# A change to a kernel

A Trainium2 kernel in raw Bass. Each change is traced through the code before it is run; then its result is given, and at the end why.

## The inputs

From the reference program:

~~~python
kernel_name = 'mk_prb_d1_jaxref_r8_855086'
_drawn_inputs = setup_inputs
def setup_inputs(seed: int=0):
    np.random.seed(seed)
    _w = jnp.asarray
    def _L0_attn_setup():
        import jax, jax.numpy as jnp
        import numpy as np
        DIM = 128
        NUM_HEADS = 16
        key = jax.random.key(seed)
        k_x, k_qw, k_qb, k_pw, k_pb = jax.random.split(key, 5)
        x = jax.random.normal(k_x, (2, 256, DIM), dtype=jnp.float32)
        s = 1.0 / np.sqrt(DIM)
        qkv_w = jax.random.uniform(k_qw, (3 * DIM, DIM), minval=-s, maxval=s, dtype=jnp.float32)
        qkv_b = jax.random.uniform(k_qb, (3 * DIM,), minval=-s, maxval=s, dtype=jnp.float32)
        proj_w = jax.random.uniform(k_pw, (DIM, DIM), minval=-s, maxval=s, dtype=jnp.float32)
        proj_b = jax.random.uniform(k_pb, (DIM,), minval=-s, maxval=s, dtype=jnp.float32)
        return {'x': x, 'qkv_w': qkv_w, 'qkv_b': qkv_b, 'proj_w': proj_w, 'proj_b': proj_b}
    _L0_attn_in = _L0_attn_setup()
    def _L0_ffn_setup():
        import jax, jax.numpy as jnp
        import numpy as np
        B, T, D, H, E, TOPK = (2, 256, 128, 512, 8, 2)
        def sq_relu(x):
            return jnp.square(jax.nn.relu(x))
        key = jax.random.key(seed)
        ks = jax.random.split(key, 6)
        s = 0.02
        return {'x': jax.random.normal(ks[0], (B, T, D), dtype=jnp.float32), 'W_router': jax.random.normal(ks[1], (D, E), dtype=jnp.float32) * s, 'W_up': jax.random.normal(ks[2], (E, D, H), dtype=jnp.float32) * s, 'W_down': jax.random.normal(ks[3], (E, H, D), dtype=jnp.float32) * s, 'W_sh_up': jax.random.normal(ks[4], (D, H), dtype=jnp.float32) * s, 'W_sh_down': jax.random.normal(ks[5], (H, D), dtype=jnp.float32) * s}
    _L0_ffn_in = _L0_ffn_setup()
    _d = {'L0_attn_x': _L0_attn_in['x'], 'L0_attn_qkv_w': _L0_attn_in['qkv_w'], 'L0_attn_qkv_b': _L0_attn_in['qkv_b'], 'L0_attn_proj_w': _L0_attn_in['proj_w'], 'L0_attn_proj_b': _L0_attn_in['proj_b'], 'L0_ffn_W_router': _L0_ffn_in['W_router'], 'L0_ffn_W_up': _L0_ffn_in['W_up'], 'L0_ffn_W_down': _L0_ffn_in['W_down'], 'L0_ffn_W_sh_up': _L0_ffn_in['W_sh_up'], 'L0_ffn_W_sh_down': _L0_ffn_in['W_sh_down']}
    _x0 = _d['L0_attn_x']
    _d['L0_attn_x'] = jax.random.normal(jax.random.fold_in(jax.random.key(seed), 1), (16, 256, 128), dtype=_x0.dtype)
    del _x0
    return _d
def setup_inputs(seed=0):
    import zlib
    import numpy as np
    out = dict(_drawn_inputs(seed))
    spreads = {}
    factors = {'L0_ffn_W_router': 3.229, 'L0_ffn_W_up': 3.105, 'L0_ffn_W_down': 2.84}
    for name, (base, spread) in spreads.items():
        noise = np.random.default_rng([zlib.crc32(name.encode()), seed]).standard_normal(out[name].shape)
        drawn = base * np.exp(spread * noise) if base else spread * noise
        out[name] = jnp.asarray(drawn.astype(out[name].dtype))
    for name, factor in factors.items():
        out[name] = (out[name] * factor).astype(out[name].dtype)
    return out
~~~

## The kernel

This version passes the check below. Parts that the changes do not touch are left out, as marked.

~~~python
from contextlib import ExitStack
import concourse.bass as bass
from concourse import mybir
F32 = mybir.dt.float32
F32R = mybir.dt.float32r
I32 = mybir.dt.int32
ALU = mybir.AluOpType
ACT = mybir.ActivationFunctionType
AX_X = mybir.AxisListType.X
P = 128
B, T, D = 16, 256, 128
NH, HD = 16, 8
GROUPS, LANES = 4, 4
TT = T // P
TILES = B * TT
E, H = 8, 512
HC = H // P
FFNS = E + 1
# ... lines 19 to 21 left out
VW = HD + 1
CHUNK = 4
PART = [8, 16, 24]
QLO, KLO = 1, 2
NU = 16
NC = 2
# ... lines 28 to 34 stand in the diff
        def sb(name, shape, dt=F32):
            return ctx.enter_context(nc.sbuf_tensor(name, shape, dt))
        def bank(name):
            return ctx.enter_context(nc.psum_tensor(name, [P, 512], F32))
        def sem(name):
            return ctx.enter_context(nc.semaphore(name))
        X = sb("X", [P, TILES, D])
        xTh = sb("xTh", [P, B * T], F32R)
        xTl = sb("xTl", [P, B * T], F32R)
        Uh = sb("Uh", [P, FFNS, H], F32R)
        Ul = sb("Ul", [P, FFNS, H], F32R)
        Dn = sb("Dn", [P, FFNS, HC, D])
        Wqh = sb("Wqh", [P, 2, GROUPS, P], F32R)
        Wql = sb("Wql", [P, 2, GROUPS, P], F32R)
        wsh = sb("wsh", [P, 3 * D], F32R)
        wsl = sb("wsl", [P, 3 * D], F32R)
        Wp = sb("Wp", [P, D])
        Wr = sb("Wr", [P, E])
        ident = sb("ident", [P, P])
        bias = sb("bias", [P, 20])
        BVP = sb("BVP", [P, 2 * D])
# ... lines 56 to 70 left out
        ys = sb("ys", [P, 2, D])
        G = sb("G", [P, 2, 2 * TT, D])
        xch = sb("xch", [P, 2, T], F32R)
        xcl = sb("xcl", [P, 2, T], F32R)
        xr = sb("xr", [P, 2, TT * D])
        Qd = sb("Qd", [P, GROUPS, T], F32R)
        tmp = sb("tmp", [P, 2, 2, T], F32R)
# ... lines 78 to 80 left out
        PT = sb("PT", [P, 4, 512])
        Mx = sb("Mx", [P, 2, TT, LANES, 2])
        NM = sb("NM", [8, 2, T], F32R)
        OS = sb("OS", [P, 2, 2, T])
        rs = sb("rs", [P, 2, 2 * TT * LANES])
        AN = sb("AN", [P, TT, D])
        AT = sb("AT", [P, T])
        R = sb("R", [P, 2 * T])
        hT = sb("hT", [P, HC, T])
        rows = PT[0:1].rearrange("p a b -> p (a b)")
        ust = OS[:].rearrange("p a b c -> p a (b c)")
        sel = G[:, 0, 0:2, :]
        wst = G[:, 1].rearrange("p a d -> p (a d)")[:, 0:3 * D]
        rr = PT[:, 0:2, :]
        hr = PT[:, 2:4, :].rearrange("p r (c m) -> p r c m", c=HC)
        xs = R[:].rearrange("p (k d) -> p k d", k=4)
        def table(k):
            w = TILES * E
            return Dn[:, LATE:].rearrange("p e c d -> p (e c d)")[:, k * w:k * w + w].rearrange("p (t e) -> p t e", e=E)
# ... lines 100 to 108 stand in the diff
        s_uh = sem("s_uh")
        s_ul = sem("s_ul")
        s_dn = sem("s_dn")
# ... lines 112 to 119 left out
        s_bias = sem("s_bias")
# ... lines 121 to 132 left out
        s_cntr = sem("s_cntr")
        s_tex = sem("s_tex")
        s_pos = sem("s_pos")
        s_scat = [sem("s_scat0"), sem("s_scat1")]
        s_xs = [sem(f"s_xs{c}") for c in range(4)]
        s_xt = sem("s_xt")
# ... lines 139 to 145 left out
        s_ys = sem("s_ys")
# ... lines 147 to 154 left out
        s_s = sem("s_s")
        s_pv = sem("s_pv")
        s_tr = sem("s_tr")
        s_ant = sem("s_ant")
        s_y = sem("s_y")
        s_mt = sem("s_mt")
# ... lines 161 to 166 left out
        s_nm = sem("s_nm")
        s_os = sem("s_os")
        s_at = sem("s_at")
        s_r = sem("s_r")
        s_mx = sem("s_mx")
        s_qk01 = sem("s_qk01")
        s_qk23 = sem("s_qk23")
        s_v = sem("s_v")
        s_rs = sem("s_rs")
        s_nrm = sem("s_nrm")
# ... lines 177 to 179 left out
        s_cmb = sem("s_cmb")
        s_res = sem("s_res")
        s_qb01 = sem("s_qb01")
        s_qb23 = sem("s_qb23")
        s_nmA = sem("s_nmA")
        s_nmB = sem("s_nmB")
        s_out = sem("s_out")
        def wait(eng, s, n):
            if not (isinstance(n, int) and n <= 0):
                eng.wait_ge(s, n)
        def batches(body, eng, after=None, routed=None):
# ... lines 191 to 214 left out
        def finals(b):
            return FINAL.get(b, ()) if isinstance(b, int) else ((b - (ROUTED_AT + 1), 4),)
        block = ctx.enter_context(nc.Block())
        @block.sync
        def _(sp):
# ... lines 220 to 230 left out
            sp.dma_start(Dn[:, 0], w_sdown.rearrange("(c p) d -> p c d", p=P)).then_inc(s_dn0, 16)
            sp.wait_ge(s_qz, 1)
            zero = Qb[:].bitcast(F32).rearrange("p a b c d -> p (a b c d)")[:, 0:NT * D // 2]
            half = NT * P // 2
# ... lines 235 to 237 left out
            sp.wait_ge(s_zero, 32)
            for e in range(LATE - 1):
                sp.dma_start(Dn[:, e + 1], w_down[e].rearrange("(c p) d -> p c d", p=P)).then_inc(s_dn, 16)
            def residual(b, r):
                sp.dma_start(xr[:, r, :].rearrange("p (t d) -> p t d", t=TT),
                             xv[:, bass.ds(b * TT, TT), :]).then_inc(s_xrl[r], 16)
            def spread(n, r, done):
                for q in range(LANES):
                    sp.dma_start(Qb[32 * q:32 * q + 32, r, 2 * n:2 * n + 2, q, :].bitcast(F32),
                                 Qd[32 * q:32 * q + 32, 2 * n:2 * n + 2, :].bitcast(F32)).then_inc(done, 16)
            def maxima(n, r, done):
                for q in range(LANES):
# ... lines 250 to 271 stand in the diff
            def store(c):
                sp.wait_ge(s_fin, c + 1)
                sp.dma_start(ov[:, bass.ds(c * TT, TT), :], X[:, bass.ds(c * TT, TT), :]).then_inc(s_out, 16)
            def routed():
                sp.wait_ge(s_scat[0], 16 * TILES)
                sp.wait_ge(s_scat[1], 16 * TILES)
                sp.wait_ge(s_h, (ROUTED_AT + 2) * NC)
                for j in range(4):
                    sp.dma_start(xs[:, j, :], slots[j * P:j * P + P]).then_inc(s_xs[j], 16)
# ... lines 281 to 292 stand in the diff
                    sp.wait_ge(s_tex, 2)
                    for e in range(LATE - 1, E):
                        sp.dma_start(Dn[:, e + 1], w_down[e].rearrange("(c p) d -> p c d", p=P)).then_inc(s_dn, 16)
            batches(body, sp, after=after, routed=routed)
            store(15)
            sp.wait_ge(s_out, 16 * B)
        @block.gpsimd
        def _(pool):
            nc.gpsimd.memset(ident[:], 0.0).then_inc(s_id, 1)
# ... lines 302 to 322 left out
            def add_bias(b, r):
                pool.wait_ge(s_xrl[r], 16 * (b // 2 + 1))
                x2 = xr[:, r, :].rearrange("p (t d) -> p t d", t=TT)
                nc.gpsimd.tensor_tensor(x2, x2, BVP[:, D:].unsqueeze(1).to_broadcast([P, TT, D]),
                                        ALU.add).then_inc(s_xrb, 1)
            def dispatch(tiles):
                for t in tiles:
# ... lines 330 to 332 left out
                    for k in range(2):
                        pool.indirect_dma_start(
                            out=slots, out_offset=bass.IndirectOffsetOnAxis(ap=pos[:, k, t:t + 1], axis=0),
                            in_=X[:, t, :], in_offset=None).then_inc(s_scat[r], 16)
# ... lines 337 to 347 left out
            pool.wait_ge(s_bias, 1)
            shares = {3: range(4, 8), 4: range(8, 16), 5: range(16, 24), 6: range(24, 32)}
            for b in range(B):
                if b >= 2:
                    pool.wait_ge(s_up, (b - 1) * NC)
                fetch(b, b % 2)
                if b == 3:
# ... lines 355 to 361 stand in the diff
                if b == 9:
                    pool.wait_ge(s_yst[0], 8 * NT)
                    pool.wait_ge(s_yst[1], 8 * NT)
                    collect(0)
# ... lines 366 to 371 stand in the diff
                    add_bias(B - 1, 1)
        @block.scalar
        def _(act):
            for e in range(FFNS):
                act.wait_ge(s_u[e % 2], 16 * (e // 2 + 1))
                nc.scalar.activation(Uh[:, e, :], ust[:, e % 2, :], ACT.Copy).then_inc(s_uh, 1)
            act.wait_ge(s_stat, 1)
            nc.scalar.activation(nrm[:, 1, :], nrm[:, 0, :], ACT.Sqrt).then_inc(s_sq, 1)
            for c in range(8):
                act.wait_ge(s_xnT, c + 1)
                nc.scalar.activation(xTh[:, 512 * c:512 * c + 512], sbank[c % 2][:], ACT.Copy).then_inc(s_hi, 1)
            act.wait_ge(s_lg, 1)
            nc.scalar.activation(table(0).rearrange("p t e -> p (t e)"), tbank[0][:, 0:TILES * E], ACT.Exp,
                                 scale=-1.0).then_inc(s_sig, 1)
            def ffn(b, k):
                if k in FILL and FILL[k][0] == "up":
# ... lines 388 to 434 stand in the diff
                r = c % 2
                if within(s, 0):
                    act.wait_ge(s_xt, s + 1)
                    wait(act, s_hu, s - 1)
                    nc.scalar.activation(xrh[:, r, :], sbank[0][:, 0:P], ACT.Copy).then_inc(s_xh, 1)
# ... lines 440 to 446 stand in the diff
        def _(dve):
            chain = [0]
            def link(ins):
                chain[0] += 1
                ins.then_inc(s_dve, 1)
                dve.wait_ge(s_dve, chain[0])
# ... lines 453 to 475 left out
            nc.vector.memset(rows[0:1, 1792:1920], 1.0).then_inc(s_rows, 1)
# ... lines 477 to 486 left out
            nc.vector.tensor_scalar(nrm[:, 0, :], mv[:, :, 1], EPS, None, ALU.add).then_inc(s_stat, 1)
            for e in range(FFNS):
                dve.wait_ge(s_uh, e + 1)
                nc.vector.tensor_tensor(Ul[:, e, :], ust[:, e % 2, :], Uh[:, e, :].bitcast(F32), ALU.subtract).then_inc(s_ul, 1)
            dve.wait_ge(s_sq, 1)
            link(nc.vector.reciprocal(nrm[:, 2, :], nrm[:, 1, :]))
            link(nc.vector.tensor_tensor(nrm[:, 3, :], nrm[:, 2, :], nrm[:, 2, :], ALU.mult))
            link(nc.vector.tensor_tensor(nrm[:, 3, :], nrm[:, 3, :], nrm[:, 0, :], ALU.mult))
# ... lines 495 to 505 stand in the diff
                nc.vector.tensor_tensor(xTl[:, cols], sbank[c % 2][:], xTh[:, cols].bitcast(F32),
                                        ALU.subtract).then_inc(s_lo, 1)
# ... lines 508 to 515 left out
            Xf = X[:].rearrange("p t d -> p (t d)")
            def bc(ap):
                return ap.unsqueeze(2).to_broadcast([P, TILES, E])
            def choose():
# ... lines 520 to 537 left out
                nc.vector.tensor_tensor(table(5), table(1), table(2), ALU.add).then_inc(s_M, 1)
                link(nc.vector.tensor_tensor(rm[:, 2, :], rm[:, 0, :], rm[:, 1, :], ALU.add))
                link(nc.vector.tensor_scalar(rm[:, 2, :], rm[:, 2, :], 1e-6, None, ALU.add))
                link(nc.vector.reciprocal(rm[:, 3, :], rm[:, 2, :]))
                for k in range(2):
                    link(nc.vector.tensor_tensor(rm[:, k, :], rm[:, k, :], rm[:, 3, :], ALU.mult))
            def place():
                dve.wait_ge(s_cnt, 1)
# ... lines 546 to 553 stand in the diff
                while step < TILES:
                    nc.vector.tensor_copy(o[:, 0:step], a[:, 0:step])
                    link(nc.vector.tensor_tensor(o[:, step:], a[:, step:], a[:, 0:TILES - step], ALU.add))
                    a, o = o, (tmp_ if o is run else run)
                    step *= 2
                cmp = at.rearrange("p t e -> p (t e)").rearrange("p (e t) -> p e t", e=E)
# ... lines 560 to 585 left out
            def ffn(b, k, q):
                if k not in FILL:
                    return
                kind, n = FILL[k]
                if kind == "up":
                    dve.wait_ge(s_r, b * NC + n + 1)
                    wait(dve, s_dwn, b)
                    nc.vector.tensor_tensor(hT[:, 2 * n:2 * n + 2, :].rearrange("p c m -> p (c m)"), R[:], R[:],
                                            ALU.mult).then_inc(s_h, 1)
                else:
# ... lines 596 to 602 stand in the diff
                    wait(dve, (s_qb01, s_qb23)[n], 64 * b)
# ... lines 604 to 616 stand in the diff
                    AN[:, :, 64 * n:64 * n + 64].rearrange("p q (h d) -> p q h d", d=HD), m[:, :, :, 0:8],
                    rs[:, n, :].rearrange("p (q h) -> p q h", q=TT).unsqueeze(3).to_broadcast([P, TT, 8, HD]),
# ... lines 619 to 660 stand in the diff
                for k in range(2):
                    for t in range(TT):
                        o = Xf[:, bass.ds((c * TT + t) * D, D)]
                        w = rm[:, k, bass.ds(c * TT + t, 1)]
                        ins = nc.vector.scalar_tensor_tensor(out=o, in0=G[:, q, k * TT + t, :], scalar=w, in1=o,
                                                             op0=ALU.mult, op1=ALU.add)
                        if k == 0:
                            ins.then_inc(s_f0, 1)
                    if k == 0:
                        dve.wait_ge(s_f0, (c + 1) * TT)
                ins.then_inc(s_fin, 1)
# ... lines 672 to 676 left out
            def step(s, i, c):
# ... lines 678 to 682 left out
                if within(s, 1):
                    dve.wait_ge(s_hu, s)
                    wait(dve, s_ht, s - 2)
                    nc.vector.tensor_scalar(rr[:, 1 - r, :], tbank[1 - r][:], 0.0, None, ALU.max).then_inc(s_rr, 1)
# ... lines 687 to 693 stand in the diff
        def _(pe):
            pe.wait_ge(s_rows, 1)
            one = rows[0:1, 1792:1793]
# ... lines 697 to 706 stand in the diff
                pe.wait_ge(s_xn, c + 1)
                if c >= 2:
                    pe.wait_ge(s_lo, c - 1)
                for t in range(CHUNK):
                    ins = nc.tensor.transpose(sbank[c % 2][:, t * P:t * P + P], X[:, CHUNK * c + t, :], ident[:])
                ins.then_inc(s_xnT, 1)
            def three(o, lh, ll, rh, rl):
                nc.tensor.matmul(o, lh, rl, start=True, stop=False)
                nc.tensor.matmul(o, ll, rh, start=False, stop=False)
                return nc.tensor.matmul(o, lh, rh, start=False, stop=True)
# ... lines 717 to 726 left out
            pe.wait_ge(s_bias, 1)
# ... lines 728 to 733 left out
            def count():
                pe.wait_ge(s_M, 1)
# ... lines 736 to 742 stand in the diff
                if k not in FILL:
                    return
# ... lines 745 to 781 stand in the diff
                for j in range(SLOTS):
                    if A:
                        if j == 0:
                            pe.wait_ge(s_nmA, 64 * (b + 1))
                        if j == 4:
                            pe.wait_ge(s_nmB, 64 * (b + 1))
                        for u in (2 * j, 2 * j + 1):
                            g, kt, half = u // 4, (u // 2) % 2, u % 2
                            wait(pe, s_e, b * NU + u - 1)
                            nc.tensor.matmul(tbank[u % 2][:], Kd[:, r, g, kt * P:kt * P + P],
# ... lines 792 to 827 stand in the diff
                                pe.wait_ge(s_qb01, 64 * (b + 2))
                            if h == 8:
                                pe.wait_ge(s_qk23, 2 * (b + 1) + 2)
                                pe.wait_ge(s_qb23, 64 * (b + 2))
                            wait(pe, s_mx, (b + 1) * NU + h - 1)
                            for t in range(TT):
                                ins = nc.tensor.matmul(sbank[h % 2][:, t * T:t * T + T],
# ... lines 835 to 886 stand in the diff
                        if j == 0:
                            pe.wait_ge(s_v, b + 1)
                            wait(pe, s_os, 2 * b)
                        if j == 4:
                            pe.wait_ge(s_os, 2 * b + 1)
                        for q in range(LANES):
                            ins = nc.tensor.matmul(obank[32 * q:32 * q + 32, (g % 2) * T:(g % 2) * T + T],
                                                   V[:, r, kt, (4 * g + q) * VW:(4 * g + q) * VW + 32],
# ... lines 895 to 900 stand in the diff
            Dnf = Dn[:].rearrange("p e c d -> p (e c d)")
            def step(s, i, c):
                r = c % 2
                if within(s, 0):
                    pe.wait_ge(s_xs[c % 4], i * 16 + (c // 4 + 1) * 16)
                    wait(pe, s_xl, s)
                    nc.tensor.transpose(sbank[0][:, 0:P], xs[:, c % 4, :], ident[:]).then_inc(s_xt, 1)
                if within(s, 3):
                    j, q = s - 3, 1 - r
                    e = expert(j)
# ... lines 911 to 917 stand in the diff
                    j = s - 2
# ... lines 919 to 925 stand in the diff
                    e = expert(j)
                    pe.wait_ge(s_xl, j + 1)
                    wait(pe, s_rr, j - 1)
                    cols = bass.ds((e + 1) * H, H)
                    three(tbank[q][:], xrh[:, q, :], xrl[:, q, :], Uhf[:, cols], Ulf[:, cols]).then_inc(s_hu, 1)
# ... lines 931 to 937 stand in the diff
                pe.wait_ge(s_ul, FFNS)
                pe.wait_ge(s_dn, 16 * E)
                steps(step, pe)
                pe.wait_ge(s_ys, NT)
            batches(body, pe, after=lambda b: count() if b == 0 else None, routed=routed)
def kernel(L0_attn_x, L0_attn_qkv_w, L0_attn_qkv_b, L0_attn_proj_w, L0_attn_proj_b, L0_ffn_W_router,
# ... lines 944 to 957 left out
    slots = nc.dram_tensor("slots", (NT * P, D), F32, kind="Internal").ap()
# ... lines 959 to 961 left out
~~~

## The check

Each version is built for the chip and then run in the instruction-level simulator with its race detector on. The run must end, and the outputs must be finite and agree with the reference within bounds. A version can fail by a data race, a semaphore race, a deadlock, NaN or inf, wrong values, a read of memory that it has not written, or a refusal by the build. The simulator fills memory that was never written with NaN and refuses most reads of bytes that still belong to an earlier tile. The race detector takes semaphore waits and drains, with what follows from them, as order. Queue order serves between TensorE's matmuls and transposes, except in the row-tile case below; on another engine it does not order a compute instruction's write after an earlier compute instruction's read, whatever the distance. It also counts as data races, when nothing orders them, two engines on one PSUM bank and 32-partition quadrant, reads included; two matmuls from different row tiles of one tiling mode into one bank and quadrant; and two Pool instructions in which different Q7 cores both read or both write the same 16 partitions, the cores being counted from each operand's start partition. A wait on an engine's compute instruction covers its earlier compute instructions. Most reads of SBUF or PSUM bytes last written under another tensor's name are refused, padding included.

## Change 1, to the kernel above

~~~diff
--- before.py
+++ after.py
@@ -28,7 +28,7 @@
 NT = TILES * 2 + E
 LATE = FFNS - 4
 ROUTED_AT = 6
-FILL = {4: ("up", 0), 7: ("up", 1), 14: ("down", 0)}
+FILL = {4: ("up", 0), 8: ("up", 1), 15: ("down", 0)}
 FINAL = {13: ((6, 2), (7, 4), (8, 6)), 14: ((9, 1), (10, 4), (11, 7)), 15: ((12, 3), (13, 6)), 16: ((14, 3),)}
 def build(nc, x, wqkvT, bqkv, wprojT, bproj, w_router, w_up, w_down, w_sup, w_sdown, slots, results, out):
     with ExitStack() as ctx:
@@ -100,9 +100,9 @@
         sbank = [bank("sbank0"), bank("sbank1")]
         tbank = [bank("tbank0"), bank("tbank1")]
         obank = bank("obank")
-        misc = bank("misc")
-        ubank = bank("ubank")
-        ybank = bank("ybank")
+        pbank = bank("pbank")
+        wbank = bank("wbank")
+        fbank = bank("fbank")
         s_x = [sem(f"s_x{c}") for c in range(4)]
         s_w = [sem(f"s_w{c}") for c in range(5)]
         s_u = [sem("s_u0"), sem("s_u1")]
@@ -250,22 +250,21 @@
                     sp.dma_start(Qb[32 * q:32 * q + 1, r, 2 * n:2 * n + 2, q, :].bitcast(F32),
                                  NM[2 * q:2 * q + 2, n, :].bitcast(F32)).then_inc(done, 16)
             def body(b, r, F, A, N, Q, S):
-                if N:
-                    sp.wait_ge(s_qk23, 2 * (b + 1) + 1)
-                    spread(1, 1 - r, s_qb23)
                 if A:
                     sp.wait_ge(s_nm, 2 * b + 2)
                     maxima(1, r, s_nmB)
                 if N:
-                    if F:
-                        sp.wait_ge(s_res, b)
-                    residual(b + 1, 1 - r)
+                    sp.wait_ge(s_qk23, 2 * (b + 1) + 1)
+                    spread(1, 1 - r, s_qb23)
+                    sp.wait_ge(s_nm, 2 * (b + 1) + 1)
+                    maxima(0, 1 - r, s_nmA)
                 if Q:
                     sp.wait_ge(s_qk01, 2 * (b + 2) + 1)
                     spread(0, r, s_qb01)
                 if N:
-                    sp.wait_ge(s_nm, 2 * (b + 1) + 1)
-                    maxima(0, 1 - r, s_nmA)
+                    if F:
+                        sp.wait_ge(s_res, b)
+                    residual(b + 1, 1 - r)
                 if S:
                     for c, _ in finals(b):
                         store(c)
@@ -281,12 +280,18 @@
                 def store_result(j, r):
                     sp.wait_ge(s_ys, j + 1)
                     sp.dma_start(results[bass.ds(j * P, P), :], ys[:, r, :]).then_inc(s_yst[r], 16)
-                with sp.Fori(0, NT // 4 - 1) as i:
+                def load(j, q):
+                    sp.wait_ge(s_xt, j - 3)
+                    sp.dma_start(xs[:, q, :], slots[bass.ds(j * P, P), :]).then_inc(s_xs[q], 16)
+                for j in range(4, 8):
+                    load(j, j % 4)
+                    if j == 7:
+                        store_result(0, 0)
+                with sp.Fori(1, NT // 4 - 1) as i:
                     for q in range(4):
-                        sp.wait_ge(s_xt, i * 4 + q + 1)
-                        sp.dma_start(xs[:, q, :], slots[bass.ds((i * 4 + (q + 4)) * P, P), :]).then_inc(s_xs[q], 16)
-                        store_result(i * 4 + q, q % 2)
-                for j in range(NT - 4, NT):
+                        load(i * 4 + (q + 4), q)
+                        store_result(i * 4 + (q - 3), (q + 1) % 2)
+                for j in range(NT - 7, NT):
                     store_result(j, j % 2)
             def after(b):
                 if b == 0:
@@ -355,7 +360,7 @@
                     pool.wait_ge(s_pos, 2)
                     pool.wait_ge(s_zero, 32)
                     dispatch(range(0, 4))
-                if b >= 1:
+                if 1 <= b < 9:
                     add_bias(b - 1, (b - 1) % 2)
                 if b in shares:
                     dispatch(shares[b])
@@ -366,6 +371,8 @@
                     collect(1)
                 if b >= 10:
                     collect(b - 8)
+                if b >= 9:
+                    add_bias(b - 1, (b - 1) % 2)
             for c in range(8, B):
                 collect(c)
                 if c == 11:
@@ -388,47 +395,48 @@
                     n = FILL[k][1]
                     act.wait_ge(s_up, b * NC + n + 1)
                     wait(act, s_h, b * NC + n)
-                    nc.scalar.activation(R[:], ubank[:], ACT.Relu).then_inc(s_r, 1)
+                    nc.scalar.activation(R[:], fbank[:], ACT.Relu).then_inc(s_r, 1)
             def partial(b, r, n, qk, produced, s_t, freed):
                 act.wait_ge(produced, 2 * b + qk + 1)
                 wait(act, freed[0], freed[1])
                 for g in range(2):
-                    ins = nc.scalar.activation(tmp[:, qk, g, :], misc[:, g * T:g * T + T], ACT.Identity,
+                    ins = nc.scalar.activation(tmp[:, qk, g, :], pbank[:, g * T:g * T + T], ACT.Identity,
                                                bias=bias[:, 10 + 4 * qk + 2 * n + g:11 + 4 * qk + 2 * n + g],
                                                scale=bias[:, 8 + qk:9 + qk])
                 ins.then_inc(s_t, 1)
+            def keep_output(b, n):
+                act.wait_ge(s_pv, b * 8 + 4 * n + 4)
+                wait(act, s_tr, 2 * b + n - 1)
+                nc.scalar.activation(OS[:, n], obank[:].rearrange("p (g q) -> p g q", g=2), ACT.Copy).then_inc(s_os, 1)
+            def keep_maxima(b, n, loaded):
+                act.wait_ge(s_mt, 2 * b + n + 1)
+                wait(act, loaded, 64 * b)
+                nc.scalar.activation(NM[:, n, :], wbank[0:8, 0:T], ACT.Copy).then_inc(s_nm, 1)
             def body(b, r, F, A, N, Q, S):
                 for j in range(SLOTS):
-                    if A:
-                        for u in (2 * j, 2 * j + 1):
+                    for u in (2 * j, 2 * j + 1):
+                        if A:
                             act.wait_ge(s_st, b * NU + u + 1)
                             wait(act, s_pv, b * 8 + j - 1)
                             nc.scalar.activation(PT[:, u % 4, :], tbank[u % 2][:], ACT.Exp, scale=SCALE).then_inc(s_e, 1)
+                        if F and u == 0:
+                            keep_output(b - 1, 1)
+                        if A and u == 8:
+                            keep_output(b, 0)
                     if N and j < 2:
                         partial(b + 1, 1 - r, 1, j, s_p23, s_t23, (s_qk01, 2 * (b + 1) + j + 1))
                     if Q and j in (4, 5):
                         partial(b + 2, r, 0, j - 4, s_p01, s_t01, (s_qk23, 2 * (b + 1) + j - 3))
-                    if F and j == 0:
-                        act.wait_ge(s_pv, b * 8)
-                        wait(act, s_tr, 2 * b - 2)
-                        nc.scalar.activation(OS[:, 1], obank[:].rearrange("p (g q) -> p g q", g=2), ACT.Copy).then_inc(s_os, 1)
-                    if A and j == 4:
-                        act.wait_ge(s_pv, b * 8 + 4)
-                        nc.scalar.activation(OS[:, 0], obank[:].rearrange("p (g q) -> p g q", g=2), ACT.Copy).then_inc(s_os, 1)
                     if N:
                         ffn(b + 1, 2 * j)
-                    if A and j == 1:
-                        act.wait_ge(s_mt, 2 * b + 2)
-                        wait(act, s_nmB, 64 * b)
-                        nc.scalar.activation(NM[:, 1, :], misc[0:8, 0:T], ACT.Copy).then_inc(s_nm, 1)
-                    if N and j == 5:
-                        act.wait_ge(s_mt, 2 * (b + 1) + 1)
-                        wait(act, s_nmA, 64 * (b + 1))
-                        nc.scalar.activation(NM[:, 0, :], misc[0:8, 0:T], ACT.Copy).then_inc(s_nm, 1)
-                    if F and j == 2:
+                    if A and j == 0:
+                        keep_maxima(b, 1, s_nmB)
+                    if F and j == 3:
                         act.wait_ge(s_ant, b)
                         wait(act, s_y, b - 1)
-                        nc.scalar.activation(AT[:], misc[:, 0:T], ACT.Copy).then_inc(s_at, 1)
+                        nc.scalar.activation(AT[:], wbank[:, 0:T], ACT.Copy).then_inc(s_at, 1)
+                    if N and j == 4:
+                        keep_maxima(b + 1, 0, s_nmA)
                     if N:
                         ffn(b + 1, 2 * j + 1)
             def step(s, i, c):
@@ -440,7 +448,7 @@
                 if within(s, 2):
                     act.wait_ge(s_ht, s - 1)
                     wait(act, s_yd, s - 3)
-                    nc.scalar.activation(hr[:, r].rearrange("p c m -> p (c m)"), (misc, ubank)[r][:],
+                    nc.scalar.activation(hr[:, r].rearrange("p c m -> p (c m)"), (wbank, fbank)[r][:],
                                          ACT.Square).then_inc(s_hr, 1)
             batches(body, act, routed=lambda: steps(step, act))
         @block.vector
@@ -495,11 +503,11 @@
             link(nc.vector.tensor_scalar(nrm[:, 3, :], nrm[:, 3, :], -0.5, 1.5, ALU.mult, ALU.add))
             link(nc.vector.tensor_tensor(nrm[:, 1, :], nrm[:, 3, :], nrm[:, 2, :], ALU.mult))
             dve.wait_ge(s_bps, 1)
-            link(nc.vector.tensor_copy(bias[:, 0:10], misc[:, 0:10]))
+            link(nc.vector.tensor_copy(bias[:, 0:10], wbank[:, 0:10]))
             for qk in range(2):
                 nc.vector.tensor_scalar(bias[:, 10 + 4 * qk:14 + 4 * qk], bias[:, 4 * qk:4 * qk + 4],
                                         bias[:, 8 + qk:9 + qk], None, ALU.mult)
-            nc.vector.tensor_copy(BVP[:], misc[:, 128:384]).then_inc(s_bias, 1)
+            nc.vector.tensor_copy(BVP[:], wbank[:, 128:384]).then_inc(s_bias, 1)
             def low_part(c):
                 dve.wait_ge(s_hi, c + 1)
                 cols = slice(512 * c, 512 * c + 512)
@@ -546,8 +554,8 @@
                 before, total, run, tmp_, at = table(6), table(7), table(3), table(4), table(0)
                 half = TILES * E
                 nc.vector.memset(cnt[:, 4, :], 0.0)
-                nc.vector.tensor_copy(before.rearrange("p t e -> p (t e)"), ybank[:, 0:half]).then_inc(s_cntr, 1)
-                nc.vector.tensor_copy(total.rearrange("p t e -> p (t e)"), ybank[:, half:2 * half]).then_inc(s_cntr, 1)
+                nc.vector.tensor_copy(before.rearrange("p t e -> p (t e)"), fbank[:, 0:half]).then_inc(s_cntr, 1)
+                nc.vector.tensor_copy(total.rearrange("p t e -> p (t e)"), fbank[:, half:2 * half]).then_inc(s_cntr, 1)
                 dve.wait_ge(s_cntr, 2)
                 a, o = total, run
                 step = 1
@@ -596,7 +604,7 @@
                     dve.wait_ge(s_dwn, b + 1)
                     dve.wait_ge(s_xrb, b + 1)
                     y = xr[:, q, :]
-                    nc.vector.tensor_tensor(y, ybank[:, 0:T], y, ALU.add).then_inc(s_cmb, 1)
+                    nc.vector.tensor_tensor(y, fbank[:, 0:T], y, ALU.add).then_inc(s_cmb, 1)
             def split(b, r, n, qk, s_t, done):
                 dve.wait_ge(s_t, 2 * b + qk + 1)
                 if qk == 0:
@@ -604,13 +612,13 @@
                 for g in range(2):
                     dst = Qd[:, 2 * n + g, :] if qk == 0 else Kd[:, r, 2 * n + g, :]
                     ins = nc.vector.scalar_tensor_tensor(
-                        out=dst, in0=misc[:, g * T:g * T + T], scalar=bias[:, 4 * qk + 2 * n + g:4 * qk + 2 * n + g + 1],
+                        out=dst, in0=pbank[:, g * T:g * T + T], scalar=bias[:, 4 * qk + 2 * n + g:4 * qk + 2 * n + g + 1],
                         in1=tmp[:, qk, g, :].bitcast(F32), op0=ALU.add, op1=ALU.subtract)
                 ins.then_inc(done, 1)
             def normalise(b, n):
                 dve.wait_ge(s_tr, 2 * b + n + 1)
                 wait(dve, s_ant, b)
-                m = misc[:].rearrange("p (q h c) -> p q h c", q=TT, c=32)
+                m = wbank[:].rearrange("p (q h c) -> p q h c", q=TT, c=32)
                 nc.vector.reciprocal(rs[:, n, :].rearrange("p (q h c) -> p q h c", q=TT, c=1), m[:, :, :, 8:9]).then_inc(s_rs, 1)
                 dve.wait_ge(s_rs, 2 * b + n + 1)
                 nc.vector.tensor_tensor(
@@ -619,42 +627,42 @@
                     ALU.mult).then_inc(s_nrm, 1)
             def body(b, r, F, A, N, Q, S):
                 for j in range(SLOTS):
+                    for h in (2 * j, 2 * j + 1):
+                        if N:
+                            dve.wait_ge(s_s, (b + 1) * NU + h + 1)
+                            wait(dve, s_mt, 2 * b + 1 + h // 8)
+                            nc.vector.tensor_reduce(Mx[:, h // 8, :, h % 4, (h // 4) % 2],
+                                                    sbank[h % 2][:].rearrange("p (q k) -> p q k", q=TT), AX_X, ALU.max,
+                                                    negate=True).then_inc(s_mx, 1)
                     if N and j < 2:
                         split(b + 1, 1 - r, 1, j, s_t23, s_qk23)
                     if N and j == 2:
                         dve.wait_ge(s_vps, b + 2)
                         nc.vector.tensor_tensor(
                             V[:, 1 - r, :, 0:NH * VW].rearrange("p t (h c) -> p t h c", c=VW)[:, :, :, 0:HD],
-                            misc[:, 0:2 * D].rearrange("p (t h d) -> p t h d", t=TT, d=HD),
+                            pbank[:, 0:2 * D].rearrange("p (t h d) -> p t h d", t=TT, d=HD),
                             BVP[:, 0:D].rearrange("p (h d) -> p h d", d=HD).unsqueeze(1).to_broadcast([P, TT, NH, HD]),
                             ALU.add).then_inc(s_v, 1)
                     if Q and j in (4, 5):
                         split(b + 2, r, 0, j - 4, s_t01, s_qk01)
-                    for half in range(2):
-                        if N:
-                            h = 2 * j + half
-                            dve.wait_ge(s_s, (b + 1) * NU + h + 1)
-                            wait(dve, s_mt, 2 * (b + 1) - 1 + h // 8)
-                            nc.vector.tensor_reduce(Mx[:, h // 8, :, h % 4, (h // 4) % 2],
-                                                    sbank[h % 2][:].rearrange("p (q k) -> p q k", q=TT), AX_X, ALU.max,
-                                                    negate=True).then_inc(s_mx, 1)
-                        if half == 1:
-                            if S:
-                                for c, at in finals(b):
-                                    if at == j:
-                                        finish(c, c % 2 if isinstance(c, int) else 1 - r)
-                            if F and j == 0:
-                                normalise(b - 1, 1)
-                            if A and j == 4:
-                                normalise(b, 0)
-                            if F and j == 3:
-                                dve.wait_ge(s_y, b)
-                                dve.wait_ge(s_cmb, b)
-                                dve.wait_ge(s_scat[1 - r], (b - 1 - (1 - r)) * 32 + 64)
-                                nc.vector.tensor_tensor(Xf[:, bass.ds((b - 1) * TT * D, TT * D)], misc[:, 0:T],
-                                                        xr[:, 1 - r, :], ALU.add).then_inc(s_res, 1)
-                        if N:
-                            ffn(b + 1, 2 * j + half, 1 - r)
+                    if N:
+                        ffn(b + 1, 2 * j, 1 - r)
+                    if F and j == 1:
+                        normalise(b - 1, 1)
+                    if F and j == 5:
+                        dve.wait_ge(s_y, b)
+                        dve.wait_ge(s_cmb, b)
+                        dve.wait_ge(s_scat[1 - r], (b - 1 - (1 - r)) * 32 + 64)
+                        nc.vector.tensor_tensor(Xf[:, bass.ds((b - 1) * TT * D, TT * D)], wbank[:, 0:T],
+                                                xr[:, 1 - r, :], ALU.add).then_inc(s_res, 1)
+                    if A and j == 6:
+                        normalise(b, 0)
+                    if S:
+                        for c, at in finals(b):
+                            if at == j:
+                                finish(c, c % 2 if isinstance(c, int) else 1 - r)
+                    if N:
+                        ffn(b + 1, 2 * j + 1, 1 - r)
             def finish(c, q):
                 dve.wait_ge(s_res, c + 1)
                 dve.wait_ge(s_G[q], (c // 2 + 1) * 64 if isinstance(c, int) else (c - (0, 1)[q]) * 32 + 64)
@@ -687,7 +695,7 @@
                 if within(s, 3):
                     dve.wait_ge(s_yd, s - 2)
                     wait(dve, s_yst[1 - r], i * 32 + (c - 3) // 2 * 16)
-                    nc.vector.tensor_copy(ys[:, 1 - r, :], (ybank, sbank[1])[1 - r][:, 0:D]).then_inc(s_ys, 1)
+                    nc.vector.tensor_copy(ys[:, 1 - r, :], (pbank, sbank[1])[1 - r][:, 0:D]).then_inc(s_ys, 1)
             batches(body, dve, after=after, routed=lambda: steps(step, dve))
             finish(15, 1)
         @block.tensor
@@ -697,10 +705,10 @@
             for qk in range(2):
                 for g in range(GROUPS):
                     a = 512 + 512 * qk + P * g
-                    nc.tensor.matmul(misc[:, 4 * qk + g:4 * qk + g + 1], rows[0:1, a:a + P], one, start=True, stop=True)
+                    nc.tensor.matmul(wbank[:, 4 * qk + g:4 * qk + g + 1], rows[0:1, a:a + P], one, start=True, stop=True)
                 a = 1536 + P * qk
-                nc.tensor.matmul(misc[:, 8 + qk:9 + qk], rows[0:1, a:a + P], one, start=True, stop=True)
-            nc.tensor.matmul(misc[:, 128:384], rows[0:1, 1792:1920], rows[0:1, 256:512],
+                nc.tensor.matmul(wbank[:, 8 + qk:9 + qk], rows[0:1, a:a + P], one, start=True, stop=True)
+            nc.tensor.matmul(wbank[:, 128:384], rows[0:1, 1792:1920], rows[0:1, 256:512],
                              start=True, stop=True).then_inc(s_bps, 1)
             pe.wait_ge(s_id, 2)
             for c in range(8):
@@ -736,7 +744,7 @@
                 pe.wait_ge(s_sel, 4)
                 pe.wait_ge(s_cmb, 2)
                 for k in range(2):
-                    ins = nc.tensor.matmul(ybank[:, k * TILES * E:(k + 1) * TILES * E], sel[:, k, :],
+                    ins = nc.tensor.matmul(fbank[:, k * TILES * E:(k + 1) * TILES * E], sel[:, k, :],
                                            table(5).rearrange("p t e -> p (t e)"), start=True, stop=True)
                 ins.then_inc(s_cnt, 1)
             def ffn(b, k, q):
@@ -745,37 +753,38 @@
                 kind, n = FILL[k]
                 if kind == "up":
                     wait(pe, s_r, b * NC + n)
+                    if n == 0:
+                        wait(pe, s_cmb, b)
+                        if isinstance(b, int) and b == 2:
+                            pe.wait_ge(s_cntr, 2)
                     for c in range(2):
                         w = slice((2 * n + c) * P, (2 * n + c + 1) * P)
-                        ins = three(ubank[:, c * T:c * T + T], Uh[:, 0, w], Ul[:, 0, w], xch[:, q, :], xcl[:, q, :])
+                        ins = three(fbank[:, c * T:c * T + T], Uh[:, 0, w], Ul[:, 0, w], xch[:, q, :], xcl[:, q, :])
                     ins.then_inc(s_up, 1)
                 else:
                     pe.wait_ge(s_h, b * NC + 2)
-                    wait(pe, s_cmb, b)
-                    if isinstance(b, int) and b == 2:
-                        pe.wait_ge(s_cntr, 2)
                     for t in range(TT):
                         for c in range(HC):
-                            ins = nc.tensor.matmul(ybank[:, t * D:t * D + D], hT[:, c, t * P:t * P + P],
+                            ins = nc.tensor.matmul(fbank[:, t * D:t * D + D], hT[:, c, t * P:t * P + P],
                                                    Dn[:, 0, c, :], start=c == 0, stop=c == HC - 1)
                     ins.then_inc(s_dwn, 1)
             def project(b, r, n, qk, done):
                 wait(pe, s_xc, 2 * (b + 1))
                 for g in range(2):
                     w = 2 * n + g
-                    ins = three(misc[:, g * T:g * T + T], Wqh[:, qk, w, :], Wql[:, qk, w, :], xch[:, r, :], xcl[:, r, :])
+                    ins = three(pbank[:, g * T:g * T + T], Wqh[:, qk, w, :], Wql[:, qk, w, :], xch[:, r, :], xcl[:, r, :])
                 ins.then_inc(done, 1)
             def turn(b, n):
                 pe.wait_ge(s_os, 2 * b + n + 1)
                 for t in range(TT):
                     for g in range(2):
-                        ins = nc.tensor.transpose(misc[:, (2 * t + g) * P:(2 * t + g) * P + P],
+                        ins = nc.tensor.transpose(wbank[:, (2 * t + g) * P:(2 * t + g) * P + P],
                                                   OS[:, n, g, t * P:t * P + P], ident[:])
                 ins.then_inc(s_tr, 1)
             def turn_max(b, n):
                 pe.wait_ge(s_mx, b * NU + 8 * n + 8)
                 for t in range(TT):
-                    ins = nc.tensor.transpose(misc[0:8, t * P:t * P + P],
+                    ins = nc.tensor.transpose(wbank[0:8, t * P:t * P + P],
                                               Mx[:, n, t].rearrange("p q g -> p (q g)"), ident[:])
                 ins.then_inc(s_mt, 1)
             def body(b, r, F, A, N, Q, S):
@@ -792,36 +801,25 @@
                                              Qb[:, r, g, 2 * half:2 * half + 2, :], start=True, stop=True).then_inc(s_st, 1)
                     if N and j == 0:
                         wait(pe, s_qk01, 2 * (b + 1) + 2)
-                        if A:
-                            pe.wait_ge(s_nm, 2 * b + 1)
                         project(b + 1, 1 - r, 1, 0, s_p23)
                     if N and j == 1:
                         pe.wait_ge(s_qk23, 2 * (b + 1) + 1)
-                        if F:
-                            pe.wait_ge(s_nrm, 2 * b)
                         project(b + 1, 1 - r, 1, 1, s_p23)
                     if N and j == 2:
                         pe.wait_ge(s_qk23, 2 * (b + 1) + 2)
-                        if A:
-                            pe.wait_ge(s_nm, 2 * b + 2)
                         for t in range(TT):
-                            ins = three(misc[:, t * D:t * D + D], xch[:, 1 - r, t * P:t * P + P],
+                            ins = three(pbank[:, t * D:t * D + D], xch[:, 1 - r, t * P:t * P + P],
                                         xcl[:, 1 - r, t * P:t * P + P], wsh[:, 2 * D:], wsl[:, 2 * D:])
                         ins.then_inc(s_vps, 1)
                     if Q and j == 4:
                         if N:
                             pe.wait_ge(s_v, b + 2)
-                        if F:
-                            pe.wait_ge(s_res, b)
                         project(b + 2, r, 0, 0, s_p01)
                     if Q and j == 5:
                         pe.wait_ge(s_qk01, 2 * (b + 2) + 1)
-                        if A:
-                            pe.wait_ge(s_nrm, 2 * b + 1)
                         project(b + 2, r, 0, 1, s_p01)
-                    for half in range(2):
+                    for h in (2 * j, 2 * j + 1):
                         if N:
-                            h = 2 * j + half
                             g, q = h // 4, h % 4
                             if h == 0:
                                 pe.wait_ge(s_qk01, 2 * (b + 1) + 2)
@@ -835,52 +833,43 @@
                                                        Qb[:, 1 - r, g, q, t * P:t * P + P], Kd[:, 1 - r, g, :],
                                                        start=True, stop=True)
                             ins.then_inc(s_s, 1)
-                        if half == 1:
-                            if F and j == 0:
-                                if N:
-                                    pe.wait_ge(s_qk23, 2 * (b + 1) + 1)
-                                elif A:
-                                    pe.wait_ge(s_nm, 2 * b + 1)
-                                else:
-                                    pe.wait_ge(s_nrm, 2 * b - 1)
-                                turn(b - 1, 1)
-                            if A and j == 1:
-                                if N:
-                                    pe.wait_ge(s_qk23, 2 * (b + 1) + 2)
-                                if F:
-                                    pe.wait_ge(s_nrm, 2 * b)
-                                turn_max(b, 1)
-                            if F and j == 2:
-                                if N:
-                                    pe.wait_ge(s_v, b + 2)
-                                if A:
-                                    pe.wait_ge(s_nm, 2 * b + 2)
-                                pe.wait_ge(s_nrm, 2 * b)
-                                for t in range(TT):
-                                    ins = nc.tensor.transpose(misc[:, t * P:t * P + P], AN[:, t, :], ident[:])
-                                ins.then_inc(s_ant, 1)
-                            if F and j == 3:
-                                pe.wait_ge(s_at, b)
-                                for t in range(TT):
-                                    ins = nc.tensor.matmul(misc[:, t * D:t * D + D], AT[:, t * P:t * P + P], Wp[:],
-                                                           start=True, stop=True)
-                                ins.then_inc(s_y, 1)
-                            if A and j == 4:
-                                if Q:
-                                    pe.wait_ge(s_qk01, 2 * (b + 2) + 1)
-                                if F:
-                                    pe.wait_ge(s_res, b)
-                                if N:
-                                    pe.wait_ge(s_v, b + 2)
-                                turn(b, 0)
-                            if N and j == 5:
-                                if Q:
-                                    pe.wait_ge(s_qk01, 2 * (b + 2) + 2)
-                                if A:
-                                    pe.wait_ge(s_nrm, 2 * b + 1)
-                                turn_max(b + 1, 0)
+                        if N and h % 2 == 0:
+                            ffn(b + 1, h, 1 - r)
+                    if A and j == 0:
+                        pe.wait_ge(s_nm, 2 * b + 1)
+                        wait(pe, s_nrm, 2 * b - 1)
+                        turn_max(b, 1)
+                    if F and j == 1:
+                        if A:
+                            pe.wait_ge(s_nm, 2 * b + 2)
+                        else:
+                            pe.wait_ge(s_nrm, 2 * b - 1)
+                        turn(b - 1, 1)
+                    if F and j == 3:
+                        pe.wait_ge(s_nrm, 2 * b)
+                        for t in range(TT):
+                            ins = nc.tensor.transpose(wbank[:, t * P:t * P + P], AN[:, t, :], ident[:])
+                        ins.then_inc(s_ant, 1)
+                    if N and j == 4:
+                        if F:
+                            pe.wait_ge(s_at, b)
+                        elif A:
+                            pe.wait_ge(s_nm, 2 * b + 2)
+                        turn_max(b + 1, 0)
+                    if F and j == 5:
+                        pe.wait_ge(s_at, b)
                         if N:
-                            ffn(b + 1, 2 * j + half, 1 - r)
+                            pe.wait_ge(s_nm, 2 * b + 3)
+                        for t in range(TT):
+                            ins = nc.tensor.matmul(wbank[:, t * D:t * D + D], AT[:, t * P:t * P + P], Wp[:],
+                                                   start=True, stop=True)
+                        ins.then_inc(s_y, 1)
+                    if A and j == 6:
+                        if F:
+                            pe.wait_ge(s_res, b)
+                        elif N:
+                            pe.wait_ge(s_nm, 2 * b + 3)
+                        turn(b, 0)
                     if A:
                         g, kt = j // 2, j % 2
                         pe.wait_ge(s_e, b * NU + 2 * j + 2)
@@ -895,6 +884,8 @@
                                                    PT[:, (2 * j + q // 2) % 4, (q % 2) * T:(q % 2) * T + T],
                                                    start=kt == 0, stop=kt == 1)
                         ins.then_inc(s_pv, 1)
+                    if N:
+                        ffn(b + 1, 2 * j + 1, 1 - r)
             def expert(j):
                 return pe.value_load(texi[0:1, bass.ds(j, 1)], min_val=0, max_val=E - 1)
             Uhf, Ulf = (w[:].rearrange("p e h -> p (e h)") for w in (Uh, Ul))
@@ -911,7 +902,7 @@
                     pe.wait_ge(s_hr, j + 1)
                     wait(pe, s_ys, j - 1)
                     for k in range(HC):
-                        ins = nc.tensor.matmul((ybank, sbank[1])[q][:, 0:D], hr[:, q, k, :],
+                        ins = nc.tensor.matmul((pbank, sbank[1])[q][:, 0:D], hr[:, q, k, :],
                                                Dnf[:, bass.ds((e + 1) * H + k * D, D)], start=k == 0, stop=k == HC - 1)
                     ins.then_inc(s_yd, 1)
                 if within(s, 2):
@@ -919,7 +910,7 @@
                     pe.wait_ge(s_rr, j + 1)
                     wait(pe, s_hr, j - 1)
                     for k in range(HC):
-                        ins = nc.tensor.transpose((misc, ubank)[r][:, k * P:k * P + P], rr[:, r, k * P:k * P + P], ident[:])
+                        ins = nc.tensor.transpose((wbank, fbank)[r][:, k * P:k * P + P], rr[:, r, k * P:k * P + P], ident[:])
                     ins.then_inc(s_ht, 1)
                 if within(s, 1):
                     j, q = s - 1, 1 - r
@@ -931,7 +922,8 @@
             def routed():
                 pe.wait_ge(s_mx, (ROUTED_AT + 2) * NU)
                 pe.wait_ge(s_e, (ROUTED_AT + 1) * NU)
-                pe.wait_ge(s_nm, 2 * (ROUTED_AT + 1) + 1)
+                pe.wait_ge(s_qk01, 2 * (ROUTED_AT + 2) + 2)
+                pe.wait_ge(s_nrm, 2 * ROUTED_AT + 1)
                 pe.wait_ge(s_r, (ROUTED_AT + 2) * NC)
                 pe.wait_ge(s_cmb, ROUTED_AT + 2)
                 pe.wait_ge(s_tex, 2)
~~~

### Trace

**Step 1. Hunks in order.**
- `FILL`: up/1 moves from k=7 to 8, down/0 from 14 to 15.
- Banks `misc`, `ubank`, `ybank` become `pbank`, `wbank`, `fbank`. There are still 8 banks: 2+2+1+3.
- SP `body`: `maxima(1)` is now first and `residual` follows `spread(0)`.
- SP `routed`: new `load`, loads run ahead of stores, and the loop starts at 1.
- Pool: `add_bias` follows `collect` for b>=9.
- ACT: `keep_output` and `keep_maxima` are moved, and AT moves to j=3.
- DVE: setup copies, `place`, `ffn`, `split` and `normalise` change bank; reductions come first in a slot, the residual add is at j=5, and `normalise(b,0)` is at j=6.
- PE: bank split, new order of `wbank` users, removed waits, y in `pbank` for routed steps, and new waits in `routed`.

**Step 2. `pbank`.** Order in body b: project(b+1,1,0), project(b+1,1,1), V, project(b+2,0,0), project(b+2,0,1).
- The waits before each are `s_qk01 2(b+1)+2`, `s_qk23 2(b+1)+1`, `s_qk23 +2`, `s_v b+2` and `s_qk01 2(b+2)+1`.
- Each names the DVE read of the previous content. `split` itself waited on `s_t`, so the ACT read is over too.
- The removed `s_nm`, `s_nrm` and `s_res` waits guarded other users of the old `misc`, and none of those uses `pbank`.

**Step 3. `wbank`, middle body b=3.**
- j0: `turn_max(3,1)` waits `s_nm` 7 and `s_nrm` 5. `normalise(2,0)` raises `s_nrm` to 5. ACT's copy makes `s_nm` 8.
- j1: `turn(2,1)` waits `s_nm` 8, and `normalise(2,1)` makes `s_nrm` 6.
- j3: the AN transposes wait `s_nrm` 6, and ACT makes `s_at` 3.
- j4: `turn_max(4,0)` waits `s_at` 3, and `s_nm` becomes 9.
- j5: y waits `s_nm` 9, and the DVE add makes `s_res` 3.
- j6: `turn(3,0)` waits `s_res` 3, and `s_nrm` becomes 7, which is what body 4's j0 needs.

Every reader is covered.

**Step 4. `wbank` ends.**
- Body -1: only `turn_max(0,0)` runs, after `pe.wait_ge(s_bias, 1)`, which covers the setup reads.
- Body 0: j0 waits `s_nm` 1; j4 takes the `elif A` branch, `s_nm` 2; j6 waits `s_nm` 3.
- Body 15 (no N): j6 waits `s_res` 15.
- Body 16 (F only): j1 waits `s_nrm` 31, which is `normalise(15,0)`.

**Step 5. `fbank`.**
- up 0 waits `s_cmb b`, so the DVE read of the last down is over. up 1 waits `s_r` 2b+1.
- down waits `s_h` 2b+2. DVE's product waited on `s_r`, so ACT has finished reading.
- `count` waits `s_cmb` 2 after body 0. The next writer is batch 2's up, which waits `s_cntr` 2.
- Is `s_r` enough for up 0? Together with `s_cmb` it is.

**Step 6. SBUF reuse.**
- `keep_output(b-1,1)` waits `s_pv` 8b and `s_tr` 2b-2, the turn that last read OS[:,1]. For n=0 it waits 2b-1, which is `turn(b-1,0)`.
- NM copies wait 64b on `s_nmB` for `keep_maxima(b,1)`, and 64(b+1) on `s_nmA` for `keep_maxima(b+1,0)`.
- Mx: `2 * b + 1 + h // 8` equals the old expression.
- AN: `normalise(b,0)` waits `s_ant b`.
- rs[:,n] is rewritten after an `s_tr` that follows PE's own wait on the earlier `s_nrm`.
- AT waits `s_y b-1`.
- xch: the last reader of batch b+1 is now the up at k=8, counted by `s_up`, on which pool's fetch waits.

**Step 7. DMA order on SP.** Could `spread(0, r)` for batch b+2 overwrite Qb groups 0 and 1 while batch b's score products read them?
- Those are slots 0..3. The project at j4 follows them on PE, and `s_qk01` follows the project.
- `spread(1, 1-r)` follows the project at j0 of body b, after batch b-1's slots 4..7.
- `maxima(0, 1-r)` follows `s_nm` 2b+3, hence the scores for h<8. Scores for h>=8 read groups 2 and 3 only.
- PE's j4 wait on `s_nmB` 64(b+1) needs `maxima(1)`, now first on SP, whose `s_nm` 2b+2 comes from j0.

**Step 8. Deadlock inside a body.**
- j0: PE scores need only DVE reductions, which now come first. `split` needs ACT's partial, and ACT's `keep_maxima` needs PE's `turn_max` of that slot.
- j4: on PE the k=8 up precedes `turn_max`, and ACT handles k=8 before `keep_maxima`, so the orders agree.
- j5: y needs `s_nm` 2b+3 from ACT j4. j6 needs DVE j5.
- j7: `finish(11)` precedes the down combine on DVE, and `collect(11)` precedes `add_bias(15)` on Pool.

No cycle.

**Step 9. Pool against the later residual.** `residual(b+1)` now waits for `s_res b`, raised at DVE j5.
- Body 7: `finish(0)` at j4 needs `collect(0)`. With `add_bias(8)` ahead of it there would be a cycle, but the new order puts `collect(0)` and `collect(1)` first.
- Body 1: the residual add waits `s_scat[0]` 64 from `dispatch(range(0, 4))`, which precedes `add_bias(2)`. Iteration 4's `add_bias(3)` needs `s_res` 2, hence batch 1's tiles, also dispatched by then.
- Body 13: `finish(8)` at j6 needs `collect(8)`, which follows `add_bias(14)`. That needs `residual(14)` and `s_res` 13, raised at j5, one slot earlier. This is tight but ordered.
- `finish(7)` at j4 needs `collect(7)`, now before `add_bias(14)`. The waits inside `collect` are left out.
- Body 14: `add_bias(15)` needs `s_res` 14 from j5, and the down combine is at j7.

**Step 10. Routed loads and stores.** NT=72.
- Loads 4..7 wait `s_xt` 1..4, and store 0 follows.
- Loop i=1..16: i=1 gives loads 8..11 and stores 1..4; i=8 gives loads 36..39 and stores 29..32; i=16 gives loads 68..71 and stores 61..64. The tail stores 65..71.
- That makes 72 stores, 36 per parity, so `8 * NT` = 576 is met.
- Parity of 4i+q-3 is (q+1)%2, as coded. xs[q] is reloaded after j-3 transposes, so item j-4 is read.
- Can the lead block? load(j) needs PE step j-4, hence at most the DVE copy of item j-9, which needs store j-11. Stores up to j-8 are already issued.

**Step 11. Routed banks.**
- `pbank`: `s_qk01` 18 is batch 8's last split of groups 0 and 1.
- `wbank`: `s_nrm` 13 is `normalise(6,0)`.
- `fbank`: `s_cmb` 8 and `s_r` 16.
- Afterwards `s_ys` NT frees `pbank`, and step 3's `s_hr` waits free `wbank` and `fbank`.
- The Trainium skill's PSUM page treats two engines on one bank and quadrant, reads included, as an error. Each handover here has a wait.

**Step 12. Legality.** Operands keep their shapes and engines. Pool touches no PSUM. Left-out lines could still hold an old bank name; nothing printed shows one.

**Step 13. Weighing.** No fault was found. The riskiest change is the late residual against `collect` and `add_bias`, closed by the `if b >= 9` placement and the j5 residual before the j6 `finish`. For bank sharing, `turn(b,0)` over y is closed by `pe.wait_ge(s_res, b)`. A pass is the forecast.

Verdict before the run: it passes the check (chance of passing: 86 in 100).

### Result

The version passed the check.

## Why change 1 passed

A near version deadlocked:

~~~text
DeadlockException: Deadlock detected!
simulate(): machine quiescent with 10 timeline(s) still parked — deadlock:
  Core 0: DVE waits for PL, PL waits for SP, SP waits for DVE.
  The program has branches, so an instruction said to be still to come may never run.
  Core 0: DVE is stuck at I-7803 (FusedRegOps, just before kernel.py:671): s_G0 (Sem155) is 0 and must be >= 64. PL I-854 (DMACopy, kernel.py:347) would add 16, but comes 3 instructions after I-849, where PL is stuck; 31 more instructions would add to it.
[cut]
~~~

From that version to this one:

~~~diff
--- before.py
+++ after.py
@@ -361,5 +361,5 @@
                     pool.wait_ge(s_zero, 32)
                     dispatch(range(0, 4))
-                if b >= 1:
+                if 1 <= b < 9:
                     add_bias(b - 1, (b - 1) % 2)
                 if b in shares:
@@ -372,4 +372,6 @@
                 if b >= 10:
                     collect(b - 8)
+                if b >= 9:
+                    add_bias(b - 1, (b - 1) % 2)
             for c in range(8, B):
                 collect(c)
~~~

The easiest place to break is batch 8's bias on Pool. In body 7, SP issues `residual(b + 1, 1 - r)` only after `sp.wait_ge(s_res, b)`, that is 7. DVE raises `s_res` to 7 at j=5, but `finish(0)` comes first, at j=4, and waits for 64 on `s_G[0]`. That count comes from `collect(0)`, in Pool's iteration 9.

The near version ran `add_bias(8)` ahead of it, behind `pool.wait_ge(s_xrl[r], 16 * (b // 2 + 1))`, 80 for the residual load not yet issued. The message shows this ring: "DVE waits for PL, PL waits for SP, SP waits for DVE", with DVE held at `s_G0` 0, needing 64. That Pool's stuck wait is the `s_xrl` one is likely; the message does not name it.

The split into `if 1 <= b < 9:` and `if b >= 9:` puts `collect(0)` and `collect(1)` first. It also keeps `collect(7)` ahead of `add_bias(14)`, where `finish(7)` at j=4 of body 13 precedes `s_res` 13 at j=5; that second ring is not run. The rule is from the code: each queue runs in order, so a wait must not stand before the instruction on which its producer depends.

On a chip. No chip run of this version is shown, and a pass in the simulator leaves that open.

The trace in hindsight. The forecast was right. Step 9 decided it: it names the very ring of the near run, `add_bias(8)` ahead of `collect(0)`, and the placement that opens it. One false statement, harmless: step 8, "PE scores need only DVE reductions"; at h=0 PE also waits for `s_qk01` 2(b+1)+2 and `s_qb01` 64(b+2), both due from the previous body. The counts in steps 3 to 7, 10 and 11 recount correctly: 72 stores, 576 per parity, `s_nrm` 13, `s_qk01` 18. Step 9 rested partly on the waits inside `collect`, and step 12 on unseen lines for old bank names; the pass settles both for the checker.

To carry over. When a residual add moves later in a body than a `finish`, follow the load that waits for that add to the queue that consumes it, and check that the gather the `finish` needs is not queued behind that consumer. Test the first batch with a `finish` and the hand-placed last ones separately.
